# A change to a kernel

A Trainium2 kernel in raw Bass. Each change is traced through the code before it is run; then its result is given, and at the end why.

## The inputs

The reference program's inputs, by name, type and shape:

~~~text
x: float32 [1250, 1024]
src: int32 [20000]
dst: int32 [20000]
edge_type_8: int32 [20000]
L0_gnn_weight: float32 [8, 1024, 1024]
L0_gnn_root: float32 [1024, 1024]
L0_gnn_bias: float32 [1024]
L0_gnn_w_gate: float32 [2048, 1024]
L0_gnn_b_gate: float32 [1024]
L1_gnn_W: float32 [1024, 1024]
L1_gnn_b: float32 [1024]
~~~

## The kernel

This version passes the check below. Parts that the changes do not touch are left out, as marked.

~~~python
import concourse.bass as bass
from concourse import mybir
from contextlib import ExitStack
F32 = mybir.dt.float32
F32R = mybir.dt.float32r
F16 = mybir.dt.float16
BF16 = mybir.dt.bfloat16
I32 = mybir.dt.int32
I16 = mybir.dt.int16
ALU = mybir.AluOpType
ACT = mybir.ActivationFunctionType
AXIS_X = mybir.AxisListType.X
P = 128
N, D, R, E = 1250, 1024, 8, 20000
NT = (N + P - 1) // P
NPAD = NT * P
LAST = N - (NT - 1) * P
KT = D // P
HW = 512
# ... lines 20 to 23 left out
ETILES = 2 * NPAIR
# ... lines 25 to 28 left out
UNITS_Y = 2 * R
TILES_BODY = 2 * NT
SUBSTEPS = 2 * TILES_BODY
YROWS = R * NPAD
NCOL = NPAD // 2
HIGH_CELL = 1 << 16
EXACT = 256
AHEAD = 2
# ... lines 37 to 43 stand in the diff
    bounds = [k * NPAIR // steps for k in range(steps + 1)]
    return {start + k: range(bounds[k], bounds[k + 1]) for k in range(steps)}
COUNT_PAIRS = spread(COUNT_FROM, COUNT_TO)
RUN0_PAIRS = spread(RUN0_FROM, RUN0_TO)
RUN1_PAIRS = spread(RUN1_FROM, RUN1_TO)
class Chain:
    def __init__(self, eng, sem):
        self.eng, self.sem, self.at = eng, sem, 0
    def link(self, ins):
        ins.then_inc(self.sem, 1)
        self.at = self.at + 1
        self.eng.wait_ge(self.sem, self.at)
def gnn_resnorm_kernel(nc, x, src, dst, edge_type, w_rel, w_root, b_root, w_gate, b_gate, w_gcn, b_gcn, out):
# ... lines 57 to 60 left out
    x1_d = dram("x1", (NPAD, D))
# ... lines 62 to 67 left out
    with ctx:
# ... lines 69 to 76 left out
        def place(name, shape, dt, where, skip=0):
            return nc.alloc_sbuf_tensor_at(name, shape, dt, offset=at[where] + skip)
# ... lines 79 to 86 left out
        XHI = place("XHI", [P, KT * NPAD], F32R, "xt_hi")
        XLO = place("XLO", [P, KT * NPAD], F32R, "xt_lo")
        WHI = place("WHI", [P, 2 * KT * HW], F32R, "w_hi")
        WLO = place("WLO", [P, 2 * KT * HW], F32R, "w_lo")
        WORK = place("WORK", [P, 7 * D], F32, "work")
        SPHI = place("SPHI", [P, 2 * D], F32R, "split_hi")
        SPLO = place("SPLO", [P, 2 * D], F32R, "split_lo")
        STAGE = place("STAGE", [P, 2, HW], F32, "stage")
        ONEHOT = place("ONEHOT", [P, 2, 2, P], F32R, "onehot")
        xhi = XHI[:, :].rearrange("p (k n) -> p k n", k=KT)
        xlo = XLO[:, :].rearrange("p (k n) -> p k n", k=KT)
        GCN = 2 * KT * HW
        gcn_hi = XHI[:, 0:GCN].rearrange("p (k n) -> p k n", k=KT)
# ... lines 100 to 105 stand in the diff
        gcn_raw = place("GCNRAW", [P, GCN], F32, "xt_lo")[:, :].rearrange("p (k n) -> p k n", k=KT)
        whi = WHI[:, :].rearrange("p (b k n) -> p b k n", b=2, k=KT)
        wlo = WLO[:, :].rearrange("p (b k n) -> p b k n", b=2, k=KT)
        hhi = WHI[:, :].rearrange("p (s n) -> p s n", s=KT)
        hlo = WLO[:, :].rearrange("p (s n) -> p s n", s=KT)
        sp_hi = SPHI[:, :].rearrange("p (r e n) -> p r e n", r=2, e=2)
        sp_lo = SPLO[:, :].rearrange("p (r e n) -> p r e n", r=2, e=2)
        HST_HI = place("HST_HI", [P, D], F32R, "stage")
        HST_LO = place("HST_LO", [P, D], F32R, "xt_hi", (UT + D) * 4)
        CIN = [place("CIN0", [P, NPAD], I16, "stage"), place("CIN1", [P, NPAD], I16, "raw_w")]
        U = WORK[:, 0:NT * HW].rearrange("p (g n) -> p g n", g=NT)
        COUNT = WORK[:, 0:NT * NPAD // 2].bitcast(I16).rearrange("p (g n) -> p g n", g=NT)
        RAW2 = place("RAW2", [P, 2, HW], F32, "raw_w")
        RAW3 = place("RAW3", [P, 2, HW], F32, "early")
# ... lines 120 to 132 stand in the diff
        CHUNK = 16
        KEYHOT = place("KEYHOT", [P, 2, CHUNK, NKEY], F16, "split_hi")
        LOCHOT = place("LOCHOT", [P, 2, CHUNK, P], F16, "split_lo")
        DSTHOT = place("DSTHOT", [P, 4, NCOL], BF16, "split_hi")
        SRCHOT = place("SRCHOT", [P, 4, P], BF16, "split_hi", 4 * NCOL * 2)
        TALLY = place("TALLY", [P, 2, NCOL], I32, "split_lo")
        WORTH = place("WORTH", [P, ETILES], F32, "raw_w")
        PADREC = place("PADREC", [P, ETILES, 4], I32, "split_hi")
        MEMB = WORK[0:EPART, 0:NT * ECOL].rearrange("p (g c) -> p g c", g=NT)
# ... lines 142 to 157 left out
        IDENT = small("IDENT", [P, P], F32)
        GROUP = small("GROUP", [1, NPAIR], I32)
        DINV = small("DINV", [P, NT], F32)
# ... lines 161 to 170 left out
        STATS = small("STATS", [P, 2, 6], F32)
# ... lines 172 to 177 left out
        PG = ctx.enter_context(nc.psum_tensor("PG", [P, 4, HW], F32))
        PM = ctx.enter_context(nc.psum_tensor("PM", [P, 4, HW], F32))
        def sem(name):
            return ctx.enter_context(nc.semaphore(name))
# ... lines 182 to 185 left out
        w0_in = [sem(f"w0_in{k}") for k in range(KT)]
        w_in = [sem(f"w_in{b}") for b in range(2)]
        w_hi = sem("w_hi")
        w_split = sem("w_split")
        gemm_done = sem("gemm_done")
        evac_done = sem("evac_done")
        y_out = [sem(f"y_out{b}") for b in range(2)]
# ... lines 193 to 217 left out
        count_out = sem("count_out")
        work_clear = sem("work_clear")
        got = [sem(f"got{b}") for b in range(ROWS)]
        msg_hi = sem("msg_hi")
        msg_split = sem("msg_split")
# ... lines 223 to 225 left out
        agg_out = sem("agg_out")
        bias_in = sem("bias_in")
        bias_gate_in = sem("bias_gate_in")
# ... lines 229 to 236 stand in the diff
        u_split = sem("u_split")
        tanh_done = sem("tanh_done")
        z_done = sem("z_done")
        z_read = sem("z_read")
        x1_ready = sem("x1_ready")
# ... lines 242 to 248 stand in the diff
        h_hi = sem("h_hi")
        h_split = sem("h_split")
        h_out = sem("h_out")
        h_in = [sem(f"h_in{s}") for s in range(KT)]
        c_in = [sem(f"c_in{b}") for b in range(2)]
        c_high = sem("c_high")
        c_split = sem("c_split")
        conv_done = sem("conv_done")
        conv_read = sem("conv_read")
        res_in = [sem(f"res_in{b}") for b in range(2)]
        bias1_in = sem("bias1_in")
        out_ready = sem("out_ready")
        out_done = [sem(f"out_done{b}") for b in range(2)]
        passed_pool = sem("passed_pool")
        passed_dve = sem("passed_dve")
# ... lines 264 to 269 stand in the diff
        @block.sync
        def _(sp):
            def load_w(raw, b, weight, h):
                for c in range(2):
                    rows = weight[c * (D // 2):(c + 1) * (D // 2), h * HW:(h + 1) * HW]
                    sp.dma_start(raw[:, c * (KT // 2):(c + 1) * (KT // 2), :],
                                 rows.rearrange("(k p) n -> p k n", p=P)).then_inc(w_in[b], 16)
            def load_unit(n, b, weight, h):
                sp.wait_ge(gemm_done, (n - 1) * NT)
                load_w(wraw[:, b, :, :], b, weight, h)
# ... lines 280 to 307 left out
            root_d, gate_d = (y_d[u * NPAD:(u + 2) * NPAD, :].rearrange("(h n) c -> n h c", h=2) for u in (UNITS_Y, UNITS_Y + 2))
            def load_root(t):
                sp.dma_start(ROOT.rearrange("p (h n) -> p h n", h=2), root_d[bass.ds(t * P, P), :, :]).then_inc(u_in, 16)
            def load_u(t):
                after(sp, u_ready, t)
# ... lines 313 to 349 stand in the diff
                sp.dma_start(hhi[:, s, :].bitcast(F32), hhi_d[s * P:(s + 1) * P, :]).then_inc(h_in[s], 16)
                sp.dma_start(hlo[:, s, :].bitcast(F32), hlo_d[s * P:(s + 1) * P, :]).then_inc(h_in[s], 16)
            def load_c(d, b):
                after(sp, c_split, d - 1)
                sp.dma_start(CIN[b][:, :], count_d[:, bass.ds(d * NPAD, NPAD)]).then_inc(c_in[b], 16)
            def load_res(d, b):
                after(sp, out_ready, d - 1)
                sp.dma_start(res[b], x1_d[bass.ds(d * P, P), :]).then_inc(res_in[b], 16)
# ... lines 358 to 364 stand in the diff
                load_res(b, b)
            for i in range(1, NT // 2):
                for b in range(2):
# ... lines 368 to 370 left out
        def _(pool):
            chain = Chain(pool, pool_chain)
            link = chain.link
# ... lines 374 to 449 left out
            for b in range(2):
                pool.wait_ge(w_got[b], 16 * RING * turns_w)
                nc.gpsimd.tensor_copy(W_EDGE[:, (turns_w - 1) * 2 * RING + b * RING:(turns_w - 1) * 2 * RING + (b + 1) * RING],
# ... lines 453 to 458 stand in the diff
                pool.wait_ge(work_clear, run + 1)
                for tile in range(ETILES):
                    after(pool, msg_split, tile + run * ETILES - (ROWS - 1))
                    pool.sem_inc(passed_pool, 1)
                    pool.indirect_dma_start(
                        out=raw[tile % ROWS], out_offset=None, in_=y_d[0:(run + 1) * YROWS, :],
                        in_offset=bass.IndirectOffsetOnAxis(ap=REC[:, tile, 0:1], axis=0),
                        bounds_check=(run + 1) * YROWS - 1, oob_is_err=False).then_inc(got[tile % ROWS], 16)
# ... lines 467 to 496 stand in the diff
        @block.tensor
        def _(pe):
            def turn_x(t):
# ... lines 500 to 502 left out
                for half in range(2):
                    g = 2 * t + half
                    after(pe, x_split, g - 3)
                    for j in range(4):
                        k = 4 * half + j
                        last = pe.transpose(PM[:, g % 4, j * P:(j + 1) * P], XIN[:, t % 2, k * P:(k + 1) * P], IDENT[:, :])
# ... lines 509 to 536 left out
            def message_pair(pair, n, run):
                pair = pair + run * NPAIR
                pe.wait_ge(pair_ready, pair * 2 + 2)
                pe.wait_ge(msg_split, pair * 2 + 2)
                pe.wait_ge(pair_added, pair - 1 + AHEAD)
                for e in range(2):
                    for a, part in enumerate((sp_hi, sp_lo)):
                        last = pe.matmul(PM[:, n % 2, :], ONEHOT[:, n % 2, e, :], part[:, n % 2, e, :],
                                         start=(e == 0 and a == 0), stop=(e == 1 and a == 1))
                last.then_inc(pair_done, 1)
            def steps(start, end, pairs={}, pair_step=None):
                for s in range(start, end):
                    gemm(s // SUBSTEPS, s % SUBSTEPS // 2, s % 2)
                    for pair in pairs.get(s, ()):
                        pair_step(pair, pair)
# ... lines 552 to 568 left out
            for jt in range(TILES_BODY):
                gemm(1, jt, 0)
                gemm(1, jt, 1)
                if 1 <= jt <= ECOL // CHUNK:
                    c = jt - 1
                    pe.wait_ge(chunk_ready, c + 1)
                    for e in range(CHUNK):
                        last = pe.matmul(PM[:, 3, 0:NKEY], LOCHOT[0:EPART, c % 2, e, :], KEYHOT[0:EPART, c % 2, e, :],
                                         start=(c == 0 and e == 0), stop=(c == ECOL // CHUNK - 1 and e == CHUNK - 1))
                    last.then_inc(chunk_done, 1)
            steps(2 * SUBSTEPS, RUN0_FROM, COUNT_PAIRS, count_pair)
            pe.wait_ge(deg_max_ready, 1)
# ... lines 581 to 638 stand in the diff
            def h_parts(s):
                if s < KT:
# ... lines 641 to 646 stand in the diff
                for s in order:
                    if first and s < KT:
                        pe.wait_ge(h_in[s], 32)
                    if first and s >= KT:
                        pe.wait_ge(h_split, s + 1)
                    if s == order[-1]:
                        with pe.If(large > 0):
# ... lines 654 to 672 stand in the diff
                for half in range(2):
                    g = 2 * t + half
                    act.wait_ge(x_turned, g + 1)
                    nc.scalar.activation(xhi[:, 4 * half:4 * half + 4, t * P:(t + 1) * P],
                                         PM[:, g % 4, :].rearrange("p (k n) -> p k n", k=4), ACT.Copy).then_inc(x_hi, 1)
            def w_high(k, high, raw):
                nc.scalar.activation(high[:, k, :], raw[:, k, :], ACT.Copy).then_inc(w_hi, 1)
            def evac(i, jt):
                q = i * TILES_BODY + jt
                b = jt % 2
                act.wait_ge(gemm_done, q + 1)
                after(act, y_out[b], i * (16 * NT) + 16 * (jt // 2))
                nc.scalar.activation(STAGE[:, b, :], PG[:, jt % 4, :], ACT.Copy).then_inc(evac_done, 1)
            def store_y(i, jt):
                q = i * TILES_BODY + jt
                b = jt % 2
                act.wait_ge(evac_done, q + 1)
                act.dma_start(y_d[bass.ds(q * P, P), :], STAGE[:, b, :]).then_inc(y_out[b], 16)
# ... lines 691 to 723 left out
            act.sem_inc(cells_taken, AHEAD)
            x_high(0)
            for k in range(KT):
                if k == KT // 2:
                    x_high(1)
                act.wait_ge(w0_in[k], 16)
                w_high(k, whi[:, 0, :, :], wraw[:, 0, :, :])
            for jt in range(TILES_BODY - 1):
                evac(0, jt)
                store_y(0, jt)
                if jt + 2 < NT:
                    x_high(jt + 2)
# ... lines 736 to 762 stand in the diff
                for half, d_ap in ((0, d0), (1, d1)):
# ... lines 764 to 811 stand in the diff
                    act.dma_start(out[bass.ds(d * P, P), :], result[b]).then_inc(out_done[b], 16)
                else:
                    act.dma_start(out[d * P:N, :], result[b][0:rows, :]).then_inc(out_done[b], 16)
# ... lines 815 to 819 left out
            for b in range(2):
                act.wait_ge(out_done[b], 16 * NT // 2)
        @block.vector
        def _(dve):
# ... lines 824 to 834 left out
            def w_low(m, k, high, low, raw):
                dve.wait_ge(w_hi, m + 1)
                V.tensor_tensor(low[:, k, :], raw[:, k, :], high[:, k, :].bitcast(F32), ALU.subtract).then_inc(w_split, 1)
# ... lines 838 to 968 left out
            def msg_low(pair, n, run):
                for e in range(2):
                    V.tensor_scalar(ONEHOT[:, n % 2, e, :], IOTA[:, 0:P], REC[:, bass.ds(pair * 2 + e, 1), 2].bitcast(F32), None,
                                    ALU.is_equal).then_inc(pair_ready, 1)
                for e in range(2):
                    dve.wait_ge(msg_hi, pair * 2 + (2 * run * NPAIR + e + 1))
                    V.scalar_tensor_tensor(sp_lo[:, n % 2, e, :], raw[(2 * n + e) % ROWS], W_EDGE[:, bass.ds(pair * 2 + e, 1)],
                                           sp_hi[:, n % 2, e, :].bitcast(F32), ALU.mult, ALU.subtract).then_inc(msg_split, 1)
            def msg_add(pair, n, run):
                g = group_of(pair)
                dve.wait_ge(pair_done, pair + (run * NPAIR + 1 + AHEAD))
                acc = U[:, bass.ds(g, 1), :].rearrange("p a n -> p (a n)")
                V.tensor_tensor(acc, acc, PM[:, n % 2, :], ALU.add).then_inc(pair_added, 1)
                dve.wait_ge(pair_added, pair + (run * NPAIR + 1 + AHEAD))
            def steps(start, end, pairs={}, prepare=None, add=None):
                for s in range(start, end):
                    for pair in pairs.get(s, ()):
                        prepare(pair, pair)
                        if pair > 0:
                            add(pair - 1, pair - 1)
                        if pair == NPAIR - 1:
                            add(pair, pair)
                    if s % 2 == 0 and s % SUBSTEPS > 0:
                        w_low_next(s // SUBSTEPS, s % SUBSTEPS // 2 - 1)
# ... lines 993 to 1005 left out
            for jt in range(TILES_BODY):
                w_low_next(1, jt)
                if jt < ECOL // CHUNK:
# ... lines 1009 to 1022 stand in the diff
            link(V.tensor_reduce(DEG_MAX[0:1, :], PM[0:1, 3, 0:P], AXIS_X, ALU.max))
            V.tensor_scalar(LARGE[:, :], DEG_MAX[0:1, :], float(EXACT), None, ALU.is_gt).then_inc(large_ready, 1)
# ... lines 1025 to 1083 stand in the diff
                V.scalar_tensor_tensor(low[:, 0:HW], PG[:, 2, :], sc, high[:, 0:HW].bitcast(F32), ALU.mult, ALU.subtract)
# ... lines 1085 to 1131 stand in the diff
                    last = V.scalar_tensor_tensor(y[:, h * HW:(h + 1) * HW], PG[:, 2 * b + h, :], DINV[:, bass.ds(d, 1)],
                                                  BIAS_GCN[:, h * HW:(h + 1) * HW], ALU.mult, ALU.add)
                last.then_inc(conv_read, 1)
                dve.wait_ge(conv_read, d + 1)
# ... lines 1136 to 1144 stand in the diff
            def two_tiles(i):
                counts_split(2 * i + 2, 0)
                finish(2 * i + 1, 1)
# ... lines 1148 to 1173 left out
~~~

## The check

Each version is built for the chip and then run in the instruction-level simulator with its race detector on. The run must end, and the outputs must be finite and agree with the reference within bounds. A version can fail by a data race, a semaphore race, a deadlock, NaN or inf, wrong values, a read of memory that it has not written, or a refusal by the build. The simulator fills memory that was never written with NaN and refuses most reads of bytes that still belong to an earlier tile. The race detector takes semaphore waits and drains, with what follows from them, as order. Queue order serves between TensorE's matmuls and transposes, except in the row-tile case below; on another engine it does not order a compute instruction's write after an earlier compute instruction's read, whatever the distance. It also counts as data races, when nothing orders them, two engines on one PSUM bank and 32-partition quadrant, reads included; two matmuls from different row tiles of one tiling mode into one bank and quadrant; and two Pool instructions in which different Q7 cores both read or both write the same 16 partitions, the cores being counted from each operand's start partition. A wait on an engine's compute instruction covers its earlier compute instructions. Most reads of SBUF or PSUM bytes last written under another tensor's name are refused, padding included.

## Change 1, to the kernel above

~~~diff
--- before.py
+++ after.py
@@ -37,7 +37,8 @@
 SETUP_STEP = 128
 COUNT_FROM, COUNT_TO = 133, 213
 RUN0_FROM, RUN0_TO = 226, 311
-RUN1_FROM, RUN1_TO = 325, 400
+RUN1_FROM, RUN1_TO = 325, 396
+TURN_STEP = 398
 STEPS_ALL = SUBSTEPS * (UNITS_Y + 4) // 2
 def spread(start, end):
     steps = end - start
@@ -100,6 +101,7 @@
         gcn_lo = XLO[:, 0:GCN].rearrange("p (k n) -> p k n", k=KT)
         UT = GCN
         ut_hi, ut_lo = XHI[:, UT:UT + D], XLO[:, UT:UT + D]
+        sp0_hi, sp0_lo = SPHI[:, 0:D], SPLO[:, 0:D]
         BIAS_GATE = place("BIAS_GATE", [P, D], F32, "xt_lo", (UT + D) * 4)
         BIAS_GCN = place("BIAS_GCN", [P, D], F32, "xt_hi", 4 * NPAD * 4)
         wraw = place("WRAW", [P, 2 * KT * HW], F32, "w_lo")[:, :].rearrange("p (b k n) -> p b k n", b=2, k=KT)
@@ -120,13 +122,14 @@
         raw = [WORK[:, 5 * D + r * HW:5 * D + (r + 1) * HW] for r in range(4)] + [RAW2[:, 0, :], RAW2[:, 1, :], RAW3[:, 0, :], RAW3[:, 1, :]]
         ROWS = len(raw)
         XIN = WORK[:, 5 * D:7 * D].rearrange("p (r n) -> p r n", r=2)
-        BIAS_ROOT, ROOT = WORK[:, 5 * D:6 * D], WORK[:, 6 * D:7 * D]
+        ROOT = WORK[:, 6 * D:7 * D]
         USUM = place("USUM", [P, D], F32, "raw_w")[:, :]
         SUMS = place("SUMS", [P, HW], F32, "onehot")[:, :]
         XROWS = place("XROWS", [P, D], F32, "records")[:, :]
-        TANH = place("TANH", [P, D], F32, "early")[:, :]
+        TANH_MAIN = place("TANH", [P, D], F32, "early")[:, :]
+        TANH_SECOND = place("TANH1", [P, D], F32, "stage")[:, :]
         GATE = place("GATE", [P, D], F32, "split_hi", 4 * D)[:, :]
-        X1 = place("X1", [P, D], F32, "split_lo", 4 * D)[:, :]
+        X1 = [place("X1", [P, D], F32, "split_lo", 4 * D)[:, :], WORK[:, 5 * D:6 * D]]
         HLAST = place("HLAST", [P, 2, D], F32R, "work")
         res = [WORK[:, (2 + b) * D:(3 + b) * D] for b in range(2)]
         result = [WORK[:, (5 + b) * D:(6 + b) * D] for b in range(2)]
@@ -229,8 +232,10 @@
         sums0_in = sem("sums0_in")
         u_in = sem("u_in")
         z_in = sem("z_in")
-        root_ready = sem("root_ready")
-        gate_ready = sem("gate_ready")
+        gcn_in = [sem(f"gcn_in{c}") for c in range(4)]
+        gcn_high_done = sem("gcn_high_done")
+        gcn_split = sem("gcn_split")
+        mixed = sem("mixed")
         u_ready = sem("u_ready")
         u_turned = sem("u_turned")
         u_hi = sem("u_hi")
@@ -242,7 +247,7 @@
         x1_turned = sem("x1_turned")
         x1_hi = sem("x1_hi")
         x1_split = sem("x1_split")
-        x1_out = sem("x1_out")
+        x1_out = [sem(f"x1_out{b}") for b in range(2)]
         var_ready = sem("var_ready")
         rstd_ready = sem("rstd_ready")
         h_done = sem("h_done")
@@ -264,6 +269,18 @@
         dve_chain = sem("dve_chain")
         pool_chain = sem("pool_chain")
         block = ctx.enter_context(nc.Block())
+        def tanh_of(t):
+            return TANH_SECOND if t == 1 else TANH_MAIN
+        def u_parts(t):
+            return (ut_hi, ut_lo) if t == 1 else (sp0_hi, sp0_lo)
+        def x1_parts(t):
+            return (sp0_hi, sp0_lo) if t == NT - 2 else (ut_hi, ut_lo)
+        def z_bank(t):
+            return 2 if t == 1 else 0
+        def counts_of(d, b):
+            if d == 0:
+                return SPHI[:, 0:NPAD], SPLO[:, 0:NPAD]
+            return XHI[:, b * NPAD:(b + 1) * NPAD], XLO[:, b * NPAD:(b + 1) * NPAD]
         def after(eng, s, value):
             if not (isinstance(value, int) and value <= 0):
                 eng.wait_ge(s, value)
@@ -313,37 +330,34 @@
                 sp.dma_start(SUMS, agg_d[bass.ds(t * P, P), :]).then_inc(u_in, 16)
                 load_root(t)
             def load_z(t):
-                after(sp, x1_ready, t)
+                after(sp, mixed, t)
                 sp.dma_start(GATE.rearrange("p (h n) -> p h n", h=2), gate_d[bass.ds(t * P, P), :, :]).then_inc(z_in, 16)
-                if isinstance(t, int) and t == NT - 1:
-                    sp.dma_start(XROWS[0:LAST, :], x[t * P:N, :]).then_inc(z_in, 16)
-                else:
-                    sp.dma_start(XROWS, x[bass.ds(t * P, P), :]).then_inc(z_in, 16)
+                rows = min(P, N - t * P)
+                sp.dma_start(XROWS[0:rows, :], x[t * P:t * P + rows, :]).then_inc(z_in, 16)
             for b in range(2):
                 sp.wait_ge(y_out[b], 16 * (UNITS_Y + 2) * NT // 2)
             sp.wait_ge(agg_out, 16)
-            sp.wait_ge(msg_split, 2 * ETILES - (ROWS - 2))
-            sp.dma_start(BIAS_ROOT, b_root.partition_broadcast(P)).then_inc(bias_in, 16)
             sp.wait_ge(msg_split, 2 * ETILES - (ROWS - 4))
             load_root(0)
             sp.wait_ge(msg_split, 2 * ETILES - (ROWS - 6))
             sp.dma_start(USUM[:, 0:HW], agg_d[0:P, :]).then_inc(sums0_in, 16)
-            load_unit(UNITS_Y + 5, 1, w_gate[0:D], 1)
             load_u(1)
             sp.wait_ge(gemm_done, (UNITS_Y + 4) * NT)
+            for k in range(KT):
+                sp.dma_start(wraw[:, 1, k, :], w_gate[k * P:(k + 1) * P, HW:D]).then_inc(w0_in[k], 16)
+            load_u(2)
             sp.dma_start(BIAS_GATE[:, :], b_gate.partition_broadcast(P)).then_inc(bias_gate_in, 16)
             for b in range(2):
                 sp.wait_ge(y_out[b], 16 * (UNITS_Y + 4) * NT // 2)
             load_z(0)
-            load_w(gcn_raw[:, :, 0:HW], 0, w_gcn, 0)
-            sp.wait_ge(w_split, (UNITS_Y + 6) * KT)
-            load_w(gcn_raw[:, :, HW:D], 1, w_gcn, 1)
-            load_u(2)
-            for i in range(0, NT - 3):
-                load_z(i + 1)
-                load_u(i + 3)
-            load_z(NT - 2)
-            load_z(NT - 1)
+            load_u(3)
+            load_z(1)
+            load_u(4)
+            load_z(2)
+            for t in range(3, NT):
+                load_z(t)
+                if t + 2 < NT:
+                    load_u(t + 2)
             sp.wait_ge(z_done, NT)
             for s in range(KT):
                 sp.wait_ge(h_out, 32 * (s + 1))
@@ -358,7 +372,8 @@
             sp.wait_ge(tanh_done, NT)
             for b in range(2):
                 load_c(b, b)
-            sp.wait_ge(x1_out, 16 * NT)
+            for b in range(2):
+                sp.wait_ge(x1_out[b], 16 * NT // 2)
             sp.wait_ge(h_done, NT)
             sp.dma_start(BIAS_GCN[:, :], b_gcn.partition_broadcast(P)).then_inc(bias1_in, 16)
             for b in range(2):
@@ -453,6 +468,10 @@
                                       WGOT[:, b, :]).then_inc(w_ready, 1)
             pool.wait_ge(cells_added, NPAIR + AHEAD)
             pool.dma_start(count_d, COUNT.rearrange("p g n -> p (g n)")).then_inc(count_out, 16)
+            def bias_into_sums(run):
+                pool.dma_start(U[:, 0, :], b_root[run * HW:(run + 1) * HW].partition_broadcast(P)).then_inc(bias_in, 16)
+            pool.wait_ge(count_out, 16)
+            bias_into_sums(0)
             for run in range(2):
                 for b in range(2):
                     pool.wait_ge(y_out[b], 16 * R * NT // 2 * (run + 1))
@@ -467,30 +486,31 @@
                 if run == 0:
                     pool.wait_ge(pair_added, NPAIR + AHEAD)
                     pool.dma_start(agg_d[0:NPAD, :].rearrange("(g p) n -> p g n", p=P), U).then_inc(agg_out, 16)
-            pool.wait_ge(bias_in, 16)
-            def add_root(t):
-                pool.wait_ge(u_in, t * 32 + 16)
-                nc.gpsimd.tensor_tensor(ROOT, ROOT, BIAS_ROOT, ALU.add).then_inc(root_ready, 1)
-            def add_gate(t):
-                pool.wait_ge(z_in, t * 32 + 32)
-                nc.gpsimd.tensor_tensor(GATE, GATE, BIAS_GATE[:, :], ALU.add).then_inc(gate_ready, 1)
+                    pool.wait_ge(agg_out, 16)
+                    bias_into_sums(1)
+            pool.wait_ge(gemm_done, (UNITS_Y + 4) * NT)
+            pool.wait_ge(w0_in[KT - 1], 32)
+            for h in range(2):
+                for c in range(2):
+                    rows = w_gcn[c * (D // 2):(c + 1) * (D // 2), h * HW:(h + 1) * HW]
+                    pool.dma_start(gcn_raw[:, c * (KT // 2):(c + 1) * (KT // 2), h * HW:(h + 1) * HW],
+                                   rows.rearrange("(k p) n -> p k n", p=P)).then_inc(gcn_in[2 * h + c], 16)
+            def gcn_low(h, k):
+                pool.wait_ge(gcn_high_done, h * KT + k + 1)
+                cols = slice(h * HW, (h + 1) * HW)
+                nc.gpsimd.tensor_tensor(gcn_lo[:, k, cols], gcn_raw[:, k, cols], gcn_hi[:, k, cols].bitcast(F32),
+                                        ALU.subtract).then_inc(gcn_split, 1)
             def rstd(t):
                 pool.wait_ge(var_ready, t + 1)
                 nc.gpsimd.tensor_tensor(RSTD[:, :], VAR[:, :], MINUS_HALF[:, 0:1], ALU.pow).then_inc(rstd_ready, 1)
-            add_root(0)
-            add_root(1)
-            pool.wait_ge(bias_gate_in, 16)
-            add_gate(0)
+            for k in range(KT // 2):
+                gcn_low(0, k)
             rstd(0)
-            add_root(2)
-            for i in range(0, NT - 3):
-                add_gate(i + 1)
-                rstd(i + 1)
-                add_root(i + 3)
-            for t in (NT - 2, NT - 1):
-                add_gate(t)
-                rstd(t)
-            for t in range(NT, 2 * NT):
+            for k in range(KT // 2, KT):
+                gcn_low(0, k)
+            for k in range(KT):
+                gcn_low(1, k)
+            for t in range(1, 2 * NT):
                 rstd(t)
             pool.wait_ge(count_out, 16)
             pool.wait_ge(agg_out, 16)
@@ -581,58 +601,69 @@
             pe.wait_ge(cells_taken, NPAIR + AHEAD)
             pe.transpose(PM[:, 3, 0:P], DEG_MAX[:, 0:1].to_broadcast([P, P]), IDENT[:, :]).then_inc(deg_max_turned, 1)
             steps(RUN0_FROM, RUN1_FROM, RUN0_PAIRS, lambda pair, n: message_pair(pair, n, 0))
-            steps(RUN1_FROM, STEPS_ALL, RUN1_PAIRS, lambda pair, n: message_pair(pair, n, 1))
+            steps(RUN1_FROM, TURN_STEP, RUN1_PAIRS, lambda pair, n: message_pair(pair, n, 1))
             def turn_u(t):
                 pe.wait_ge(u_ready, t + 1)
                 after(pe, u_split, t)
                 for k in range(KT):
                     last = pe.transpose(PM[:, k // 4, (k % 4) * P:(k % 4 + 1) * P], USUM[:, k * P:(k + 1) * P], IDENT[:, :])
                 last.then_inc(u_turned, 1)
-            def gate(t):
+            def gate(t, h):
+                bank = z_bank(t) + h
                 pe.wait_ge(u_split, t + 1)
-                after(pe, z_read, t)
-                for h in range(2):
-                    for k in range(KT):
-                        if h == 1 and isinstance(t, int) and t == 0:
-                            pe.wait_ge(w_split, (UNITS_Y + 5) * KT + k + 1)
-                        for n, (lhs, rhs) in enumerate(((ut_hi, whi), (ut_hi, wlo), (ut_lo, whi))):
-                            last = pe.matmul(PG[:, h, :], lhs[:, k * P:(k + 1) * P], rhs[:, h, k, :],
-                                             start=(k == 0 and n == 0), stop=(k == KT - 1 and n == 2))
-                last.then_inc(z_done, 1)
+                if t < 2:
+                    pe.wait_ge(evac_done, (UNITS_Y + 3) * NT + 6 + bank + 1)
+                after(pe, z_read, t if t > 2 else t - 1)
+                high, low = u_parts(t)
+                for k in range(KT):
+                    if t == 0:
+                        pe.wait_ge(w_split, (UNITS_Y + 4 + h) * KT + k + 1)
+                    for n, (lhs, rhs) in enumerate(((high, whi), (high, wlo), (low, whi))):
+                        last = pe.matmul(PG[:, bank, :], lhs[:, k * P:(k + 1) * P], rhs[:, h, k, :],
+                                         start=(k == 0 and n == 0), stop=(k == KT - 1 and n == 2))
+                if h == 1:
+                    last.then_inc(z_done, 1)
             def turn_x1(t):
                 pe.wait_ge(x1_ready, t + 1)
                 after(pe, x1_split, t)
                 for k in range(KT):
-                    last = pe.transpose(PM[:, 2 + k // 4, (k % 4) * P:(k % 4 + 1) * P], X1[:, k * P:(k + 1) * P], IDENT[:, :])
+                    last = pe.transpose(PM[:, 2 + k // 4, (k % 4) * P:(k % 4 + 1) * P], X1[t % 2][:, k * P:(k + 1) * P], IDENT[:, :])
                 last.then_inc(x1_turned, 1)
             def conv_in(t):
                 pe.wait_ge(x1_split, t + 1)
                 after(pe, h_split, t)
+                if t == 0:
+                    pe.wait_ge(z_read, 2)
+                high, low = x1_parts(t)
                 for h in range(2):
                     for k in range(KT):
-                        if isinstance(t, int) and t == 0:
-                            pe.wait_ge(w_split, (UNITS_Y + 6 + h) * KT + k + 1)
-                        for n, (lhs, rhs) in enumerate(((SPHI, gcn_hi), (SPHI, gcn_lo), (SPLO, gcn_hi))):
+                        if t == 0:
+                            pe.wait_ge(gcn_split, h * KT + k + 1)
+                        for n, (lhs, rhs) in enumerate(((high, gcn_hi), (high, gcn_lo), (low, gcn_hi))):
                             last = pe.matmul(PG[:, 2 + h, :], lhs[:, k * P:(k + 1) * P], rhs[:, k, h * HW:(h + 1) * HW],
                                              start=(k == 0 and n == 0), stop=(k == KT - 1 and n == 2))
                 last.then_inc(h_done, 1)
-            pe.wait_ge(w_split, (UNITS_Y + 5) * KT)
             turn_u(0)
-            gate(0)
+            steps(TURN_STEP, STEPS_ALL)
             turn_u(1)
-            gate(1)
-            turn_x1(0)
+            gate(0, 0)
+            gate(1, 0)
+            gate(0, 1)
             turn_u(2)
-            conv_in(0)
-            turn_x1(1)
-            for i in range(1, NT - 2):
-                gate(i + 1)
-                turn_u(i + 2)
+            gate(1, 1)
+            gate(2, 0)
+            for i in range(NT - 3):
+                turn_x1(i)
+                gate(i + 2, 1)
+                turn_u(i + 3)
                 conv_in(i)
-                turn_x1(i + 1)
-            gate(NT - 1)
+                gate(i + 3, 0)
+            turn_x1(NT - 3)
+            gate(NT - 1, 1)
+            turn_x1(NT - 2)
+            conv_in(NT - 3)
+            turn_x1(NT - 1)
             conv_in(NT - 2)
-            turn_x1(NT - 1)
             conv_in(NT - 1)
             pe.wait_ge(large_ready, 1)
             large = pe.value_load(LARGE[0:1, 0:1], min_val=0, max_val=1)
@@ -641,6 +672,7 @@
                     return hhi[:, s, :], hlo[:, s, :]
                 return (HLAST[:, 0, :], HLAST[:, 1, :]) if s == KT else (ut_hi, ut_lo)
             def conv(d, b, first):
+                c_hi, c_lo = counts_of(d, b)
                 pe.wait_ge(c_high, d + 1)
                 after(pe, conv_read, d - 1)
                 order = [KT] + list(range(KT)) + [KT + 1]
@@ -654,19 +686,37 @@
                             pe.wait_ge(c_split, d + 1)
                             for s_low in order:
                                 for h in range(2):
-                                    pe.matmul(PG[:, 2 * b + h, :], XLO[:, b * NPAD + s_low * P:b * NPAD + (s_low + 1) * P],
+                                    pe.matmul(PG[:, 2 * b + h, :], c_lo[:, s_low * P:(s_low + 1) * P],
                                               h_parts(s_low)[0][:, h * HW:(h + 1) * HW], start=False, stop=False)
                     for n, part in enumerate(h_parts(s)):
                         for h in range(2):
-                            last = pe.matmul(PG[:, 2 * b + h, :], XHI[:, b * NPAD + s * P:b * NPAD + (s + 1) * P],
+                            last = pe.matmul(PG[:, 2 * b + h, :], c_hi[:, s * P:(s + 1) * P],
                                              part[:, h * HW:(h + 1) * HW], start=(s == order[0] and n == 0),
                                              stop=(s == order[-1] and n == 1))
                 last.then_inc(conv_done, 1)
+            def conv_by_halves(d, b):
+                c_hi, c_lo = counts_of(d, b)
+                pe.wait_ge(c_high, d + 1)
+                after(pe, conv_read, d - 1)
+                for h in range(2):
+                    for s in range(KT + 2):
+                        for n, part in enumerate(h_parts(s)):
+                            last = pe.matmul(PG[:, 2 * b + h, :], c_hi[:, s * P:(s + 1) * P], part[:, h * HW:(h + 1) * HW],
+                                             start=(s == 0 and n == 0), stop=(s == KT + 1 and n == 1))
+                        if s == KT:
+                            with pe.If(large > 0):
+                                pe.wait_ge(c_split, d + 1)
+                                for s_low in range(KT + 2):
+                                    pe.matmul(PG[:, 2 * b + h, :], c_lo[:, s_low * P:(s_low + 1) * P],
+                                              h_parts(s_low)[0][:, h * HW:(h + 1) * HW], start=False, stop=False)
+                    last.then_inc(conv_done, 1)
             for b in range(2):
                 conv(b, b, b == 0)
             for i in range(1, NT // 2):
                 for b in range(2):
-                    conv(2 * i + b, b, False)
+                    if 2 * i + b < NT - 1:
+                        conv(2 * i + b, b, False)
+            conv_by_halves(NT - 1, 1)
         @block.scalar
         def _(act):
             def x_high(t):
@@ -736,27 +786,29 @@
                 w_high_next(0, jt)
             steps(SUBSTEPS, RUN0_FROM, COUNT_PAIRS)
             steps(RUN0_FROM, RUN1_FROM, RUN0_PAIRS, 0)
-            steps(RUN1_FROM, STEPS_ALL, RUN1_PAIRS, 1)
-            evac(UNITS_Y // 2 + 1, TILES_BODY - 1)
-            store_y(UNITS_Y // 2 + 1, TILES_BODY - 1)
+            steps(RUN1_FROM, TURN_STEP, RUN1_PAIRS, 1)
             def gate_high():
-                act.wait_ge(w_in[1], (UNITS_Y + 6) // 2 * 32)
                 for k in range(KT):
+                    act.wait_ge(w0_in[k], 32)
                     w_high(k, whi[:, 1, :, :], wraw[:, 1, :, :])
             def gcn_high(h):
                 cols = slice(h * HW, (h + 1) * HW)
-                act.wait_ge(w_in[h], (UNITS_Y + 7 + h) // 2 * 32)
                 for k in range(KT):
-                    w_high(k, gcn_hi[:, :, cols], gcn_raw[:, :, cols])
+                    act.wait_ge(gcn_in[2 * h + k // (KT // 2)], 16)
+                    nc.scalar.activation(gcn_hi[:, k, cols], gcn_raw[:, k, cols], ACT.Copy).then_inc(gcn_high_done, 1)
             def u_high(t):
                 act.wait_ge(u_turned, t + 1)
-                after(act, z_done, t)
+                if t == 1:
+                    act.wait_ge(gemm_done, (UNITS_Y + 4) * NT)
+                else:
+                    after(act, z_done, t if t > 2 else t - 1)
                 for half in range(2):
-                    nc.scalar.activation(ut_hi[:, half * HW:(half + 1) * HW], PM[:, half, :], ACT.Copy).then_inc(u_hi, 1)
+                    nc.scalar.activation(u_parts(t)[0][:, half * HW:(half + 1) * HW], PM[:, half, :], ACT.Copy).then_inc(u_hi, 1)
             def tanh_u(t):
                 act.wait_ge(u_ready, t + 1)
-                after(act, x1_ready, t)
-                nc.scalar.activation(TANH, USUM, ACT.Tanh).then_inc(tanh_done, 1)
+                if t != 1:
+                    after(act, mixed, t if t > 2 else t - 1)
+                nc.scalar.activation(tanh_of(t), USUM, ACT.Tanh).then_inc(tanh_done, 1)
             def h_high(t, d0, d1):
                 act.wait_ge(h_done, t + 1)
                 act.wait_ge(dinv_ready, 1)
@@ -764,48 +816,56 @@
                     nc.scalar.activation(d_ap, PG[:, 2 + half, :], ACT.Copy, scale=DINV[:, bass.ds(t, 1)]).then_inc(h_hi, 1)
             def x1_high(t):
                 act.wait_ge(x1_turned, t + 1)
-                after(act, h_done, t)
+                if t == 0:
+                    act.wait_ge(z_done, 2)
+                elif t == NT - 2:
+                    act.wait_ge(z_done, NT)
+                else:
+                    act.wait_ge(h_done, t if t < NT - 2 else t - 1)
                 for half in range(2):
-                    nc.scalar.activation(SPHI[:, half * HW:(half + 1) * HW], PM[:, 2 + half, :], ACT.Copy).then_inc(x1_hi, 1)
-                act.dma_start(x1_d[bass.ds(t * P, P), :], X1).then_inc(x1_out, 16)
+                    nc.scalar.activation(x1_parts(t)[0][:, half * HW:(half + 1) * HW], PM[:, 2 + half, :], ACT.Copy).then_inc(x1_hi, 1)
+                act.dma_start(x1_d[bass.ds(t * P, P), :], X1[t % 2]).then_inc(x1_out[t % 2], 16)
             def h_store(t):
                 act.wait_ge(h_split, t + 1)
                 act.dma_start(hhi_d[bass.ds(t * P, P), :], HST_HI[:, :].bitcast(F32)).then_inc(h_out, 16)
                 act.dma_start(hlo_d[bass.ds(t * P, P), :], HST_LO[:, :].bitcast(F32)).then_inc(h_out, 16)
+            def staged_h(t):
+                if t == 0:
+                    act.wait_ge(mixed, 2)
+                after(act, h_out, t * 32)
+                h_high(t, HST_HI[:, 0:HW], HST_HI[:, HW:D])
             u_high(0)
+            tanh_u(0)
+            steps(TURN_STEP, STEPS_ALL)
+            evac(UNITS_Y // 2 + 1, TILES_BODY - 1)
+            store_y(UNITS_Y // 2 + 1, TILES_BODY - 1)
+            u_high(1)
+            for b in range(2):
+                act.wait_ge(y_out[b], 16 * (UNITS_Y + 4) * NT // 2)
+            tanh_u(1)
             gate_high()
-            tanh_u(0)
-            u_high(1)
-            tanh_u(1)
+            u_high(2)
             gcn_high(0)
+            tanh_u(2)
             x1_high(0)
             gcn_high(1)
+            for i in range(NT - 3):
+                if i > 0:
+                    x1_high(i)
+                u_high(i + 3)
+                tanh_u(i + 3)
+                staged_h(i)
+                h_store(i)
+            x1_high(NT - 3)
+            x1_high(NT - 2)
+            staged_h(NT - 3)
+            h_store(NT - 3)
+            x1_high(NT - 1)
+            h_high(NT - 2, HLAST[:, 0, 0:HW], HLAST[:, 0, HW:D])
+            h_high(NT - 1, ut_hi[:, 0:HW], ut_hi[:, HW:D])
+            act.wait_ge(h_out, 32 * KT)
             for b in range(2):
-                act.wait_ge(y_out[b], 16 * (UNITS_Y + 4) * NT // 2)
-            def tile_body(t, staged):
-                if t_in(t + 2):
-                    u_high(t + 2)
-                if staged:
-                    after(act, h_out, t * 32)
-                    h_high(t, HST_HI[:, 0:HW], HST_HI[:, HW:D])
-                else:
-                    place_h = HLAST[:, 0, :] if t == NT - 2 else ut_hi
-                    h_high(t, place_h[:, 0:HW], place_h[:, HW:D])
-                if t_in(t + 1):
-                    x1_high(t + 1)
-                if t_in(t + 2):
-                    tanh_u(t + 2)
-                if staged:
-                    h_store(t)
-            def t_in(t):
-                return not isinstance(t, int) or t < NT
-            tile_body(0, True)
-            for i in range(1, NT - 2):
-                tile_body(i, True)
-            tile_body(NT - 2, False)
-            tile_body(NT - 1, False)
-            act.wait_ge(h_out, 32 * KT)
-            act.wait_ge(x1_out, 16 * NT)
+                act.wait_ge(x1_out[b], 16 * NT // 2)
             def store(d, b, rows):
                 act.wait_ge(out_ready, d + 1)
                 if rows == P:
@@ -1009,14 +1069,17 @@
                     hot_chunk(jt)
                 if jt == ECOL // CHUNK + 2:
                     inverse_counts()
+            def start_sums(run):
+                dve.wait_ge(bias_in, run * 16 + 16)
+                V.tensor_copy(U[:, 1:NT, :], U[:, 0:1, :].to_broadcast([P, NT - 1, HW])).then_inc(work_clear, 1)
+                dve.wait_ge(work_clear, run + 1)
             steps(2 * SUBSTEPS, SETUP_STEP)
             count_setup()
             steps(SETUP_STEP, COUNT_TO, COUNT_PAIRS, count_hot, count_add)
             dve.wait_ge(count_out, 16)
             for row in raw:
                 V.memset(row, 0.0)
-            V.memset(WORK[:, 0:NT * HW], 0.0).then_inc(work_clear, 1)
-            dve.wait_ge(work_clear, 1)
+            start_sums(0)
             steps(COUNT_TO, RUN0_FROM)
             dve.wait_ge(dinv_ready, 1)
             dve.wait_ge(deg_max_turned, 1)
@@ -1025,59 +1088,58 @@
             steps(RUN0_FROM, RUN0_TO, RUN0_PAIRS, lambda pair, n: msg_low(pair, n, 0), lambda pair, n: msg_add(pair, n, 0))
             dve.wait_ge(agg_out, 16)
             V.tensor_scalar(REC[:, :, 0], REC[:, :, 0], float(YROWS), None, ALU.add)
-            V.memset(WORK[:, 0:NT * HW], 0.0).then_inc(work_clear, 1)
-            dve.wait_ge(work_clear, 2)
+            start_sums(1)
             steps(RUN0_TO, RUN1_FROM)
-            steps(RUN1_FROM, STEPS_ALL, RUN1_PAIRS, lambda pair, n: msg_low(pair, n, 1), lambda pair, n: msg_add(pair, n, 1))
+            steps(RUN1_FROM, TURN_STEP, RUN1_PAIRS, lambda pair, n: msg_low(pair, n, 1), lambda pair, n: msg_add(pair, n, 1))
             def gate_low():
                 for k in range(KT):
                     w_low((UNITS_Y + 5) * KT + k, k, whi[:, 1, :, :], wlo[:, 1, :, :], wraw[:, 1, :, :])
-            def gcn_low(h):
-                cols = slice(h * HW, (h + 1) * HW)
-                for k in range(KT):
-                    w_low((UNITS_Y + 6 + h) * KT + k, k, gcn_hi[:, :, cols], gcn_lo[:, :, cols], gcn_raw[:, :, cols])
-            def make_first_u():
-                dve.wait_ge(sums0_in, 16)
-                dve.wait_ge(root_ready, 1)
-                V.tensor_tensor(USUM[:, 0:HW], USUM[:, 0:HW], ROOT[:, 0:HW], ALU.add)
-                V.tensor_tensor(USUM[:, HW:D], U[:, 0, :], ROOT[:, HW:D], ALU.add).then_inc(u_ready, 1)
             def make_u(t):
-                dve.wait_ge(root_ready, t + 1)
+                dve.wait_ge(u_in, t * 32 + 16)
+                if t == 0:
+                    dve.wait_ge(sums0_in, 16)
                 after(dve, u_turned, t)
                 after(dve, tanh_done, t)
-                V.tensor_tensor(USUM[:, 0:HW], SUMS, ROOT[:, 0:HW], ALU.add)
-                V.tensor_tensor(USUM[:, HW:D], U[:, bass.ds(t, 1), :].rearrange("p a n -> p (a n)"), ROOT[:, HW:D],
-                                ALU.add).then_inc(u_ready, 1)
+                V.tensor_tensor(USUM[:, 0:HW], USUM[:, 0:HW] if t == 0 else SUMS, ROOT[:, 0:HW], ALU.add)
+                V.tensor_tensor(USUM[:, HW:D], U[:, t, :], ROOT[:, HW:D], ALU.add).then_inc(u_ready, 1)
             def u_low(t):
+                high, low = u_parts(t)
                 dve.wait_ge(u_hi, t * 2 + 2)
-                V.tensor_tensor(ut_lo[:, 0:HW], PM[:, 0, :], ut_hi[:, 0:HW].bitcast(F32), ALU.subtract)
-                V.tensor_tensor(ut_lo[:, HW:D], PM[:, 1, :], ut_hi[:, HW:D].bitcast(F32), ALU.subtract).then_inc(u_split, 1)
+                V.tensor_tensor(low[:, 0:HW], PM[:, 0, :], high[:, 0:HW].bitcast(F32), ALU.subtract)
+                V.tensor_tensor(low[:, HW:D], PM[:, 1, :], high[:, HW:D].bitcast(F32), ALU.subtract).then_inc(u_split, 1)
             def norm(y, ready, t):
                 for h in range(2):
                     last = V.bn_stats(STATS[:, h, :], y[:, h * HW:(h + 1) * HW])
                 link(last)
+                norm_from_stats(y, ready, t)
+            def norm_from_stats(y, ready, t):
                 dve.sem_inc(passed_dve, 1)
                 link(V.bn_aggr(MV[:, :], STATS[:, :, :].rearrange("p a b -> p (a b)")))
                 V.tensor_scalar(VAR[:, :], MV[:, 1:2], EPS, None, ALU.add).then_inc(var_ready, 1)
                 dve.wait_ge(rstd_ready, t + 1)
                 V.tensor_scalar(y, y, MV[:, 0:1], RSTD[:, 0:1], ALU.subtract, ALU.mult).then_inc(ready, 1)
+            def before_z(t):
+                tanh = tanh_of(t)
+                dve.wait_ge(tanh_done, t + 1)
+                dve.wait_ge(z_in, t * 32 + 32)
+                if t == 0:
+                    dve.wait_ge(bias_gate_in, 16)
+                V.tensor_tensor(tanh, tanh, XROWS, ALU.subtract)
+                link(V.tensor_tensor(GATE, GATE, BIAS_GATE[:, :], ALU.add))
             def make_z(t):
-                dve.wait_ge(tanh_done, t + 1)
-                dve.wait_ge(gate_ready, t + 1)
-                V.tensor_tensor(TANH, TANH, XROWS, ALU.subtract)
+                bank = z_bank(t)
                 dve.wait_ge(z_done, t + 1)
-                V.tensor_tensor(GATE[:, 0:HW], PG[:, 0, :], GATE[:, 0:HW], ALU.add)
-                V.tensor_tensor(GATE[:, HW:D], PG[:, 1, :], GATE[:, HW:D], ALU.add).then_inc(z_read, 1)
+                V.tensor_tensor(GATE[:, 0:HW], PG[:, bank, :], GATE[:, 0:HW], ALU.add)
+                V.tensor_tensor(GATE[:, HW:D], PG[:, bank + 1, :], GATE[:, HW:D], ALU.add).then_inc(z_read, 1)
             def blend(t):
+                y = X1[t % 2]
                 dve.wait_ge(z_read, t + 1)
-                after(dve, x1_turned, t)
-                after(dve, x1_out, t * 16)
-                link(V.tensor_tensor(GATE, GATE, TANH, ALU.mult))
-                link(V.scalar_tensor_tensor(X1, XROWS, 2.0, GATE, ALU.mult, ALU.add))
-                norm(X1, x1_ready, t)
-            def make_x1(t):
-                make_z(t)
-                blend(t)
+                after(dve, x1_turned, t - 1)
+                after(dve, x1_out[t % 2], t // 2 * 16)
+                link(V.tensor_tensor(GATE, GATE, tanh_of(t), ALU.mult))
+                link(V.scalar_tensor_tensor(y, XROWS, 2.0, GATE, ALU.mult, ALU.add))
+                dve.sem_inc(mixed, 1)
+                norm(y, x1_ready, t)
             def h_low(t, high, low):
                 dve.wait_ge(h_hi, t * 2 + 2)
                 sc = DINV[:, bass.ds(t, 1)]
@@ -1085,47 +1147,66 @@
                 V.scalar_tensor_tensor(low[:, HW:D], PG[:, 3, :], sc, high[:, HW:D].bitcast(F32), ALU.mult,
                                        ALU.subtract).then_inc(h_split, 1)
             def x1_low(t):
+                high, low = x1_parts(t)
                 dve.wait_ge(x1_hi, t * 2 + 2)
-                V.tensor_tensor(SPLO[:, 0:HW], PM[:, 2, :], SPHI[:, 0:HW].bitcast(F32), ALU.subtract)
-                V.tensor_tensor(SPLO[:, HW:D], PM[:, 3, :], SPHI[:, HW:D].bitcast(F32), ALU.subtract).then_inc(x1_split, 1)
-            make_first_u()
+                V.tensor_tensor(low[:, 0:HW], PM[:, 2, :], high[:, 0:HW].bitcast(F32), ALU.subtract)
+                V.tensor_tensor(low[:, HW:D], PM[:, 3, :], high[:, HW:D].bitcast(F32), ALU.subtract).then_inc(x1_split, 1)
+            make_u(0)
+            steps(TURN_STEP, STEPS_ALL)
             u_low(0)
+            make_u(1)
+            u_low(1)
             gate_low()
-            make_u(1)
+            make_u(2)
+            before_z(0)
             make_z(0)
-            u_low(1)
+            u_low(2)
             blend(0)
-            make_u(2)
-            gcn_low(0)
+            make_u(3)
+            before_z(1)
+            make_z(1)
             x1_low(0)
-            gcn_low(1)
-            for i in range(0, NT - 3):
-                u_low(i + 2)
-                make_x1(i + 1)
+            blend(1)
+            for i in range(NT - 3):
+                if i > 0:
+                    x1_low(i)
+                    before_z(i + 2)
+                    make_z(i + 2)
+                    u_low(i + 3)
+                else:
+                    u_low(i + 3)
+                    before_z(i + 2)
+                    make_z(i + 2)
+                blend(i + 2)
+                if i + 4 < NT:
+                    make_u(i + 4)
                 h_low(i, HST_HI[:, :], HST_LO[:, :])
-                x1_low(i + 1)
-                make_u(i + 3)
-            u_low(NT - 1)
-            make_x1(NT - 2)
+            x1_low(NT - 3)
+            before_z(NT - 1)
+            make_z(NT - 1)
+            x1_low(NT - 2)
+            blend(NT - 1)
             h_low(NT - 3, HST_HI[:, :], HST_LO[:, :])
-            x1_low(NT - 2)
-            make_x1(NT - 1)
-            h_low(NT - 2, HLAST[:, 0, :], HLAST[:, 1, :])
             x1_low(NT - 1)
             def counts_high(d, b):
                 dve.wait_ge(c_in[b], (d - b) * 8 + 16)
-                dve.wait_ge(h_done, NT)
+                dve.wait_ge(h_done, NT if d > 0 else NT - 1)
+                if d == 0:
+                    dve.wait_ge(x1_out[0], 16 * NT // 2)
                 after(dve, conv_done, d - 1)
-                V.tensor_copy(XHI[:, b * NPAD:(b + 1) * NPAD], CIN[b][:, :]).then_inc(c_high, 1)
+                V.tensor_copy(counts_of(d, b)[0], CIN[b][:, :]).then_inc(c_high, 1)
             def counts_low(d, b):
                 dve.wait_ge(c_high, d + 1)
-                V.tensor_tensor(XLO[:, b * NPAD:(b + 1) * NPAD], CIN[b][:, :], XHI[:, b * NPAD:(b + 1) * NPAD].bitcast(F32),
-                                ALU.subtract).then_inc(c_split, 1)
+                high, low = counts_of(d, b)
+                V.tensor_tensor(low, CIN[b][:, :], high.bitcast(F32), ALU.subtract).then_inc(c_split, 1)
             def counts_split(d, b):
                 counts_high(d, b)
                 counts_low(d, b)
             def finish(d, b):
                 y = result[b]
+                if d == NT - 1:
+                    finish_halves(d, b)
+                    return
                 dve.wait_ge(conv_done, d + 1)
                 after(dve, out_done[b], (d - b) * 8)
                 for h in range(2):
@@ -1136,9 +1217,23 @@
                 dve.wait_ge(res_in[b], (d - b) * 8 + 16)
                 link(V.scalar_tensor_tensor(y, y, 0.0, res[b], ALU.max, ALU.add))
                 norm(y, out_ready, d + NT)
+            def finish_halves(d, b):
+                y = result[b]
+                after(dve, out_done[b], (d - b) * 8)
+                dve.wait_ge(res_in[b], (d - b) * 8 + 16)
+                for h in range(2):
+                    half = y[:, h * HW:(h + 1) * HW]
+                    dve.wait_ge(conv_done, d + h + 1)
+                    link(V.scalar_tensor_tensor(half, PG[:, 2 * b + h, :], DINV[:, d:d + 1], BIAS_GCN[:, h * HW:(h + 1) * HW],
+                                                ALU.mult, ALU.add))
+                    link(V.scalar_tensor_tensor(half, half, 0.0, res[b][:, h * HW:(h + 1) * HW], ALU.max, ALU.add))
+                    last = V.bn_stats(STATS[:, h, :], half)
+                link(last)
+                norm_from_stats(y, out_ready, d + NT)
             counts_high(0, 0)
+            h_low(NT - 2, HLAST[:, 0, :], HLAST[:, 1, :])
+            counts_low(0, 0)
             h_low(NT - 1, ut_hi, ut_lo)
-            counts_low(0, 0)
             counts_split(1, 1)
             dve.wait_ge(bias1_in, 16)
             finish(0, 0)
~~~

### Trace

1. Hunks in order.
- RUN1_TO becomes 396 and TURN_STEP is 398. `sp0_hi`/`sp0_lo` alias SPHI/SPLO 0:D.
- BIAS_ROOT goes. TANH_SECOND is added on `stage`. X1 becomes two buffers, one of them WORK 5D:6D.
- Semaphores: `gcn_in`, `gcn_high_done`, `gcn_split`, `mixed`, and `x1_out` per buffer.
- Helpers choose U, X1, TANH, z-bank and count buffers by tile.
- SP: load order changes, and the last weight loads count on `w0_in`.
- Pool: bias goes into U, Pool loads the gcn weights and makes `gcn_lo`.
- PE: split gates, new tile order, `conv_by_halves`.
- ACT and DVE: matching reorder, `start_sums`, `finish_halves`.

2. Constants: NT=10, KT=8, STEPS_ALL=400, 200 gemms. Does moving the last pairs to 396 break a pairing? PE, ACT and DVE all iterate the same RUN1_PAIRS up to 398. DVE's last `add` waits the last `pair_done`, so every message read of SPHI, ONEHOT and PM 0/1 is over before `make_u(0)`. Closed.

3. Bias in U. Run 0: Pool waits `count_out` 16, then DMAs U[:,0]. DVE waits `bias_in` 16, copies to tiles 1..9 and increments `work_clear` to 1. Run 1: Pool waits `pair_added`, then `agg_out` 16, and issues the second bias DMA. DVE waits `agg_out` 16, then `bias_in` 32, and reaches `work_clear` 2, which Pool awaits only after issuing. Each U half carries its own b_root half, so the dropped BIAS_ROOT add is made up. COUNT's bytes are free by `count_out`.

4. Rows reused. ROOT covers raw rows 2 and 3 and USUM[0:HW] is row 4; SP waits `msg_split` 2*ETILES-4 and -2. X1[1] covers rows 0 and 1, written in `blend(1)`; DVE's earlier reads are covered because PE waited `msg_split` before `pair_done`, and ACT's reads by `msg_hi`. TANH_MAIN on rows 6 and 7 is written after `u_ready` 1, hence after all messages.

5. Gate banks. evac q=196 is jt 16, bank 0. `gate(0,0)` waits `evac_done` 190+6+0+1=197; `gate(0,1)` 198; `gate(1,0)` 199; `gate(1,1)` 200. These match banks 0 to 3. The Trainium skill's PSUM page says `first_mm` clears only its own bank and quadrants, so interleaving the groups of tiles 0 and 1 is safe. `gate(2,*)` waits `z_read` 1, `gate(3,*)` 3; `conv_in(0)` waits `z_read` 2 before banks 2 and 3.

6. Weights. `w0_in[k]` goes 16 to 32 after `gemm_done` 200, so WRAW buffer 1 is free. ACT waits 32; w_hi 169.. matches `(UNITS_Y+5)*KT+k+1`. PE waits `w_split` 161+k for h=0 and 169+k for h=1. Unit 20's split lines are left out; its wait value agrees with the old 168.

7. gcn weights. Pool's DMAs follow `gemm_done` 200; each of the four semaphores gets one 16. ACT waits `gcn_in[2h+k//4]`, Pool waits `gcn_high_done` 8h+k+1 and writes over the same columns it reads, PE waits `gcn_split`. GpSimd takes SBUF operands only here, all from partition 0, so the same core owns each partition. No PSUM operand reaches Pool.

8. U and TANH buffers. U0 is in sp0, U1 in ut, U2 onward in sp0. `u_high(0)` follows `u_turned` 1, after PE's last sp read. `u_high(1)` waits `gemm_done` 200 before XHI columns. `u_high(2)` waits `z_done` 1, `u_high(3)` 3. `tanh_u(1)` on `stage` follows both final `y_out` waits; `tanh_u(2)` waits `mixed` 1, `tanh_u(3)` 3. HST_HI reuses `stage` after `mixed` 2.

9. Could the first tiles deadlock? `make_u(1)` needs `tanh_done` 1, which ACT gives before its last steps. `gate_low` needs only ACT's `gate_high`. `u_turned` 3 follows `make_u(2)`, and `gcn_high(0)` follows `u_high(2)`. Pool's `rstd(0)` needs `gcn_high_done` 4, available before `x1_high(0)`. `rstd(1)` needs 16, reached by `gcn_high(1)` after `x1_high(0)`, which depends on `x1_ready` 1 and `z_done` 2. `gate(2,0)` needs `u_low(2)`, placed before `blend(0)`. No ring.

10. Trip i=0: PE `turn_x1(0)`, `gate(2,1)`, `turn_u(3)`, `conv_in(0)`, `gate(3,0)`; DVE `u_low(3)`, z(2), `blend(2)`, `make_u(4)`, `h_low(0)`. `make_u(4)` needs `tanh_done` 4, given by `tanh_u(3)` after `mixed` 3, and `u_in` 144. Trip i=1: `x1_low(1)` needs `x1_high(1)` with `h_done` 1; z(3) needs `gate(3,1)`, issued before `turn_u(4)`; `u_low(4)` needs `u_ready` 5 from the earlier trip. SP's `load_z(3)` waits `mixed` 3, `load_u(5)` `u_ready` 5.

11. X1 slots: `blend(2)` waits `x1_turned` 1 and `x1_out[0]` 16; `blend(9)` waits `x1_turned` 8 and `x1_out[1]` 64, four stores. Correct.

12. Tail. `x1_high(8)` writes sp0 after `z_done` 10; `x1_high(9)` writes ut after `h_done` 8, so `conv_in(7)` has read it. `conv_in(8)` needs `h_split` 8, which `h_low(7)` gives. `counts_high(0,0)` waits `h_done` 9 before `h_low(8)`; `conv_in(9)` needs `h_split` 9. Is that circular? `h_done` 9 comes from `conv_in(8)`, and the count load needs `h_out` 256 from `h_store(7)`, so it is not.

13. Count tile 0 takes SPHI/SPLO 0:1280, past D, into GATE and X1[0]. `blend(9)`'s linked reads free GATE. `x1_out[0]` 80 covers the store of tile 8, and `h_done` 9 covers PE's `turn_x1(8)` and `conv_in(8)`. Tile 1 uses XHI/XLO 1280:2560 after `h_done` 10. All 1280 columns are written under SPHI and SPLO before PE reads.

14. result[0] is X1[1]'s memory. `finish(0,0)` follows `bias1_in`, whose DMA SP issues after both `x1_out` totals of 80; PE's `turn_x1(9)` read is covered through `x1_hi` 20. Banks 2 and 3 pass to `conv(1)` after `h_low(9)`, covered by `c_high` 2.

15. `conv_by_halves(9,1)` takes `conv_done` 9 to 10 and 11; DVE waits 10 and 11. It starts after `conv_read` 8, so `finish(7)` has read the banks. Bank 2 is read while PE fills bank 3. Out slot: `out_done[1]` 64. `rstd_ready` reaches 20 from Pool's range to 19. No printed waiter needs `conv_read` 10.

16. The shown places agree. The riskiest new access is count tile 0 over GATE and X1[0], closed by `dve.wait_ge(x1_out[0], 16 * NT // 2)` with `h_done` at NT-1. The residual risk lies in the omitted step bodies around 398. The forecast is a pass.

Verdict before the run: it passes the check (chance of passing: 83 in 100).

### Result

The version passed the check. It also gave the right result on a Trainium2 chip.

## Why change 1 passed

A near version failed with a semaphore race:

~~~text
SemaphoreRace: DVE (I-22744) waits for semaphore $187 x1_out >= 128, which can be met by Activation (I-15488) (incremented it to 128) and also by Activation (I-15493) (incremented it to 144): on hardware the wait may pass after either.
~~~

From that version to this one:

~~~diff
--- before.py
+++ after.py
@@ -248,5 +248,5 @@
         x1_hi = sem("x1_hi")
         x1_split = sem("x1_split")
-        x1_out = sem("x1_out")
+        x1_out = [sem(f"x1_out{b}") for b in range(2)]
         var_ready = sem("var_ready")
         rstd_ready = sem("rstd_ready")
@@ -373,5 +373,6 @@
             for b in range(2):
                 load_c(b, b)
-            sp.wait_ge(x1_out, 16 * NT)
+            for b in range(2):
+                sp.wait_ge(x1_out[b], 16 * NT // 2)
             sp.wait_ge(h_done, NT)
             sp.dma_start(BIAS_GCN[:, :], b_gcn.partition_broadcast(P)).then_inc(bias1_in, 16)
@@ -824,5 +825,5 @@
                 for half in range(2):
                     nc.scalar.activation(x1_parts(t)[0][:, half * HW:(half + 1) * HW], PM[:, 2 + half, :], ACT.Copy).then_inc(x1_hi, 1)
-                act.dma_start(x1_d[bass.ds(t * P, P), :], X1[t % 2]).then_inc(x1_out, 16)
+                act.dma_start(x1_d[bass.ds(t * P, P), :], X1[t % 2]).then_inc(x1_out[t % 2], 16)
             def h_store(t):
                 act.wait_ge(h_split, t + 1)
@@ -864,5 +865,6 @@
             h_high(NT - 1, ut_hi[:, 0:HW], ut_hi[:, HW:D])
             act.wait_ge(h_out, 32 * KT)
-            act.wait_ge(x1_out, 16 * NT)
+            for b in range(2):
+                act.wait_ge(x1_out[b], 16 * NT // 2)
             def store(d, b, rows):
                 act.wait_ge(out_ready, d + 1)
@@ -1134,5 +1136,5 @@
                 dve.wait_ge(z_read, t + 1)
                 after(dve, x1_turned, t - 1)
-                after(dve, x1_out, (t - 1) * 16)
+                after(dve, x1_out[t % 2], t // 2 * 16)
                 link(V.tensor_tensor(GATE, GATE, tanh_of(t), ALU.mult))
                 link(V.scalar_tensor_tensor(y, XROWS, 2.0, GATE, ALU.mult, ALU.add))
@@ -1191,5 +1193,5 @@
                 dve.wait_ge(h_done, NT if d > 0 else NT - 1)
                 if d == 0:
-                    dve.wait_ge(x1_out, 16 * (NT - 1))
+                    dve.wait_ge(x1_out[0], 16 * NT // 2)
                 after(dve, conv_done, d - 1)
                 V.tensor_copy(counts_of(d, b)[0], CIN[b][:, :]).then_inc(c_high, 1)
~~~

The easiest place to break is reuse of the two X1 buffers near the tail. ACT issues `x1_high(NT - 3)` and `x1_high(NT - 2)` back to back, so the stores of tiles 7 and 8 may be in flight together when DVE reaches `blend(9)`.

The near version had one `x1_out` and waited `(t - 1) * 16`, which is 128 at t=9. The message says that 128 can be met by the increment to 128 and also by the one to 144. These are likely the stores of tiles 7 and 8. DMA page: two DMAs in flight on one semaphore can fill a count before the earlier one has landed, so tile 7's buffer could be overwritten too early.

Here the line is `after(dve, x1_out[t % 2], t // 2 * 16)`. At t=9 it waits `x1_out[1]` for 64, which is the stores of tiles 1, 3, 5 and 7. Tile 9 is stored only after `blend(9)`, so nothing else can meet the wait. `counts_high` likewise waits `x1_out[0]` for 80, all five even stores.

For middle trips, `h_store(i)` waits for an `h_low(i)` that follows `blend(i + 2)`, which keeps the next store behind. The kernel before the change had one X1 and waited `t * 16`, every earlier store.

The trace in hindsight. Step 11 decided it: it takes `x1_out[1]` 64 as "four stores", the exact set for `blend(9)`. It leaves unsaid that tiles 7 and 8 can be in flight together, which is why the split semaphore matters. Step 13's 80 for tile 8's store is also right. Step 6 rested on left-out lines for unit 20's split, and step 16 left the omitted step bodies open. The pass settles both for the check.

To carry over. When one buffer becomes two and their DMA stores may overlap, check that each wait names a semaphore on which every store it does not count is ordered after the wait or after the increments it counts, as with one `x1_out` per X1 buffer.
